# A change to a kernel

A Trainium2 kernel in Tile for eight cores. Each change is traced through the code before it is run; then its result is given, and at the end why.

## The reference

~~~python
import numpy as np
import jax
import jax.numpy as jnp
def _softmax(x, axis=-1):
    return jax.nn.softmax(x, axis=axis)
def _gelu(x):
    return jax.nn.gelu(x, approximate=True)
def _silu(x):
    return jax.nn.silu(x)
def _sigmoid(x):
    return jax.nn.sigmoid(x)
def _layernorm(x, axis=-1, eps=1e-05):
    m = jnp.mean(x, axis=axis, keepdims=True)
    v = jnp.var(x, axis=axis, keepdims=True)
    return (x - m) / jnp.sqrt(v + eps)
def _scatter_add(tgt, idx, src, axis=0):
    return tgt.at[idx].add(src)
def _segment_sum(src, seg, n):
    return jax.ops.segment_sum(src, seg, n)
kernel_name = 'mk_macaron_d1_jaxref_r8_fc1be9'
def setup_float32(seed: int=0):
    np.random.seed(seed)
    _w = jnp.asarray
    def _L0_attn_setup():
        import jax, jax.numpy as jnp
        import numpy as np
        import math
        D_MODEL = 128
        N_HEADS = 16
        D_HEAD = D_MODEL // N_HEADS
        BLOCK = 256
        ROPE_BASE = 10000.0
        B, N = (2, 256)
        HEAD_TYPES = np.arange(N_HEADS) % 4
        PI_BITS = (HEAD_TYPES >> 1 & 1).astype(np.float32)
        E_BITS = (HEAD_TYPES & 1).astype(np.float32)
        def _rotate(t, cos, sin):
            t1 = t[..., 0::2]
            t2 = t[..., 1::2]
            r1 = t1 * cos - t2 * sin
            r2 = t1 * sin + t2 * cos
            return jnp.stack([r1, r2], axis=-1).reshape(t.shape)
        key = jax.random.key(0)
        k1, k2, k3 = jax.random.split(key, 3)
        x = jax.random.normal(k1, (B, N, D_MODEL), dtype=jnp.float32)
        w_qkv = jax.random.normal(k2, (D_MODEL, 3 * D_MODEL), dtype=jnp.float32) * D_MODEL ** (-0.5)
        w_o = jax.random.normal(k3, (D_MODEL, D_MODEL), dtype=jnp.float32) * D_MODEL ** (-0.5)
        log_xi = jnp.full((N_HEADS,), math.log(BLOCK / 8.0), dtype=jnp.float32)
        return {'x': x, 'w_qkv': w_qkv, 'w_o': w_o, 'log_xi': log_xi}
    _L0_attn_in = _L0_attn_setup()
    def _L0_ffn_setup():
        import jax, jax.numpy as jnp
        import numpy as np
        D_MODEL = 128
        D_FF = 512
        NUM_EXPERTS = 8
        TOP_K = 2
        BATCH = 4
        SEQ = 256
        key = jax.random.key(0)
        ks = jax.random.split(key, 8)
        s = 0.02
        x = jax.random.normal(ks[0], (BATCH, SEQ, D_MODEL), dtype=jnp.float32)
        router_w = jax.random.normal(ks[1], (D_MODEL, NUM_EXPERTS), dtype=jnp.float32) * s
        router_b = jnp.zeros((NUM_EXPERTS,), dtype=jnp.float32)
        W1 = jax.random.normal(ks[2], (NUM_EXPERTS, D_MODEL, D_FF), dtype=jnp.float32) * s
        b1 = jnp.zeros((NUM_EXPERTS, D_FF), dtype=jnp.float32)
        W2 = jax.random.normal(ks[3], (NUM_EXPERTS, D_FF, D_MODEL), dtype=jnp.float32) * s
        b2 = jnp.zeros((NUM_EXPERTS, D_MODEL), dtype=jnp.float32)
        return {'x': x, 'router_w': router_w, 'router_b': router_b, 'W1': W1, 'b1': b1, 'W2': W2, 'b2': b2}
    _L0_ffn_in = _L0_ffn_setup()
    _d = {'L0_attn_x': _L0_attn_in['x'], 'L0_attn_w_qkv': _L0_attn_in['w_qkv'], 'L0_attn_w_o': _L0_attn_in['w_o'], 'L0_attn_log_xi': _L0_attn_in['log_xi'], 'L0_ffn_router_w': _L0_ffn_in['router_w'], 'L0_ffn_router_b': _L0_ffn_in['router_b'], 'L0_ffn_W1': _L0_ffn_in['W1'], 'L0_ffn_b1': _L0_ffn_in['b1'], 'L0_ffn_W2': _L0_ffn_in['W2'], 'L0_ffn_b2': _L0_ffn_in['b2']}
    _x0 = _d['L0_attn_x']
    _d['L0_attn_x'] = jax.random.normal(jax.random.fold_in(jax.random.key(0), 1), (8, 512, 128), dtype=_x0.dtype)
    del _x0
    return _d
def reference_float32(L0_attn_x, L0_attn_w_qkv, L0_attn_w_o, L0_attn_log_xi, L0_ffn_router_w, L0_ffn_router_b, L0_ffn_W1, L0_ffn_b1, L0_ffn_W2, L0_ffn_b2):
    def _L0_attn_ref(x, w_qkv, w_o, log_xi):
        import jax, jax.numpy as jnp
        import numpy as np
        import math
        D_MODEL = 128
        N_HEADS = 16
        D_HEAD = D_MODEL // N_HEADS
        BLOCK = 256
        ROPE_BASE = 10000.0
        B, N = (2, 256)
        HEAD_TYPES = np.arange(N_HEADS) % 4
        PI_BITS = (HEAD_TYPES >> 1 & 1).astype(np.float32)
        E_BITS = (HEAD_TYPES & 1).astype(np.float32)
        def _rotate(t, cos, sin):
            t1 = t[..., 0::2]
            t2 = t[..., 1::2]
            r1 = t1 * cos - t2 * sin
            r2 = t1 * sin + t2 * cos
            return jnp.stack([r1, r2], axis=-1).reshape(t.shape)
        b, n, _ = x.shape
        H, dh = (N_HEADS, D_HEAD)
        qkv = (x @ w_qkv).reshape(b, n, 3, H, dh)
        q = jnp.transpose(qkv[:, :, 0], (0, 2, 1, 3))
        k = jnp.transpose(qkv[:, :, 1], (0, 2, 1, 3))
        v = jnp.transpose(qkv[:, :, 2], (0, 2, 1, 3))
        pos = jnp.arange(n, dtype=jnp.float32)
        inv_freq = ROPE_BASE ** (-(jnp.arange(0, dh, 2, dtype=jnp.float32) / dh))
        theta = pos[:, None] * inv_freq[None, :]
        cos, sin = (jnp.cos(theta), jnp.sin(theta))
        pi = jnp.asarray(PI_BITS)[None, :, None, None]
        q = pi * _rotate(q, cos, sin) + (1.0 - pi) * q
        k = pi * _rotate(k, cos, sin) + (1.0 - pi) * k
        d_mat = jnp.abs(pos[:, None] - pos[None, :])
        xi = jnp.exp(log_xi)
        e = jnp.asarray(E_BITS)[:, None, None]
        decay = -e * d_mat[None, :, :] / xi[:, None, None]
        causal = jnp.where(pos[:, None] >= pos[None, :], 0.0, -jnp.inf)
        bias = decay + causal[None, :, :]
        scores = jnp.einsum('bhqd,bhkd->bhqk', q, k) * dh ** (-0.5) + bias[None]
        attn = jax.nn.softmax(scores, axis=-1)
        out = jnp.einsum('bhqk,bhkd->bhqd', attn, v)
        out = jnp.transpose(out, (0, 2, 1, 3)).reshape(b, n, H * dh)
        return out @ w_o
    def _L0_ffn_ref(x, router_w, router_b, W1, b1, W2, b2):
        import jax, jax.numpy as jnp
        import numpy as np
        D_MODEL = 128
        D_FF = 512
        NUM_EXPERTS = 8
        TOP_K = 2
        BATCH = 4
        SEQ = 256
        logits = jnp.einsum('bsd,de->bse', x, router_w) + router_b
        topk_scores, topk_idx = jax.lax.top_k(logits, TOP_K)
        topk_gates = jax.nn.softmax(topk_scores, axis=-1)
        onehot = jax.nn.one_hot(topk_idx, NUM_EXPERTS, dtype=x.dtype)
        combine = jnp.einsum('bsk,bske->bse', topk_gates, onehot)
        combine_e = jnp.moveaxis(combine, -1, 0)
        def expert_step(acc, params):
            w1, bb1, w2, bb2, c = params
            h = jax.nn.relu(jnp.einsum('bsd,df->bsf', x, w1) + bb1)
            y = jnp.einsum('bsf,fd->bsd', h, w2) + bb2
            return (acc + y * c[..., None], None)
        out, _ = jax.lax.scan(expert_step, jnp.zeros_like(x), (W1, b1, W2, b2, combine_e))
        return out
    x = L0_attn_x
    x = x + 0.5 * _L0_ffn_ref(_layernorm(x, axis=-1), L0_ffn_router_w, L0_ffn_router_b, L0_ffn_W1, L0_ffn_b1, L0_ffn_W2, L0_ffn_b2)
    x = x + _L0_attn_ref(_layernorm(x, axis=-1), L0_attn_w_qkv, L0_attn_w_o, L0_attn_log_xi)
    x = x + 0.5 * _L0_ffn_ref(_layernorm(x, axis=-1), L0_ffn_router_w, L0_ffn_router_b, L0_ffn_W1, L0_ffn_b1, L0_ffn_W2, L0_ffn_b2)
    return x
def setup_inputs():
    return {k: jnp.asarray(v).astype(jnp.bfloat16) for k, v in setup_float32(0).items()}
def reference(**inputs):
    out = reference_float32(**{k: v.astype(jnp.float32) for k, v in inputs.items()})
    return jax.tree.map(lambda v: v.astype(jnp.bfloat16), out)
~~~

## The kernel

This version passes the check below.

~~~python
import math
from contextlib import ExitStack
import ml_dtypes
import numpy as np
import concourse.bass as bass
from concourse import mybir
BF = mybir.dt.bfloat16
F32 = mybir.dt.float32
U32 = mybir.dt.uint32
ACT = mybir.ActivationFunctionType
ALU = mybir.AluOpType
AX = mybir.AxisListType
ENG = mybir.EngineType
NE, D, FF, NH, DH, T, P, H = 8, 128, 512, 16, 8, 512, 128, 256
EPS = 1e-5
SC = 1.0 / math.sqrt(DH)
def input_shard_spec():
    return {"L0_attn_x": (("core_a", "core_b", "hbm"), None, None)}
def _tables():
    bf = ml_dtypes.bfloat16
    pos = np.arange(T, dtype=np.float32)
    inv = (10000.0 ** (-(np.arange(0, DH, 2, dtype=np.float32) / DH))).astype(np.float32)
    th = pos[:, None] * inv[None, :]
    cos, sin = np.cos(th), np.sin(th)
    rope = np.zeros((P, 2, T), np.float32)
    tmask = np.zeros((P, 4), np.float32)
    for r in range(P):
        t, j = (r % 32) // 8, r % 8
        tmask[r, t] = 1.0
        if t >= 2:
            rope[r, 0] = cos[:, j // 2]
            rope[r, 1] = sin[:, j // 2] * (-1.0 if j % 2 == 0 else 1.0)
        else:
            rope[r, 0] = 1.0
    cmat = np.eye(P, dtype=np.float32) - 1.0 / P
    k = np.arange(P)
    mask = (k[None, :] >= k[:, None]).astype(np.float32)
    sel = np.zeros((P, NE, P), np.float32)
    for e in range(NE):
        sel[e, e, :] = 1.0
    bcon = np.concatenate([cmat, np.eye(P, dtype=np.float32)], 1).astype(bf)
    dist = np.stack([k - 64.0 - 128.0 * dl for dl in range(4)], 1).astype(np.float32)
    ebit = np.broadcast_to((np.arange(NH) % 2).astype(np.float32), (P, NH))
    small = np.concatenate([cmat, tmask, dist, ebit, np.broadcast_to(np.arange(NE, dtype=np.float32), (P, NE))], 1)
    j = np.arange(T)
    rel = (j[None, :] - 384 - k[:, None]).astype(np.float32)
    safe = np.stack([np.minimum(rel, 0.0), np.where(rel <= 0, 0.0, -1e30)], 1).astype(np.float32)
    heads = (np.arange(P)[:, None] // 8 == np.arange(NH)[None, :]).astype(bf)
    return dict(safe=safe, heads=heads, rope=rope, bcon=bcon, mask=mask.astype(bf), sel=sel[0:NE].astype(bf), small=small)
BIAS = {}
QK_MAX = 84.0
class Res:
    def __init__(self, pool):
        self.pool, self.left, self.buf, self.n = pool, 0, None, {}
    def first_last(self, key, total):
        i = self.n.get(key, 0)
        self.n[key] = i + 1
        return i == 0, i == total - 1
class Task:
    __slots__ = ("engs", "fn", "deps", "succ", "res", "ready", "lat", "mode", "bl", "end", "eng", "nd", "idx", "group")
class Planner:
    def __init__(self, pools, bias):
        self.tasks, self.keys, self.bias, self.group = [], {}, bias, ""
        self.pools = {k: [(0.0, b) for b in v] for k, v in pools.items()}
    def res(self, pool):
        return Res(pool)
    def task(self, engs, fn, r=(), w=(), a=(), hold=(), ready=0.0, lat=0.0, mode="full"):
        t = Task()
        t.engs, t.fn, t.ready, t.lat, t.mode = engs, fn, ready, lat, mode
        t.group = self.group
        t.deps, t.succ, t.end, t.eng, t.idx = set(), [], None, None, len(self.tasks)
        t.res = [k for k in dict.fromkeys(list(r) + list(w) + list(a) + list(hold)) if isinstance(k, Res)]
        for k in t.res:
            k.left += 1
        for k in r:
            s = self.keys.setdefault(k, [[], [], []])
            t.deps.update(s[1] or s[0])
            s[2].append(t)
        for k in a:
            s = self.keys.setdefault(k, [[], [], []])
            t.deps.update(s[0])
            t.deps.update(s[2])
            s[1].append(t)
        for k in w:
            s = self.keys.setdefault(k, [[], [], []])
            t.deps.update(s[0] + s[1] + s[2])
            self.keys[k] = [[t], [], []]
        t.deps.discard(t)
        self.tasks.append(t)
        return t
    def lag(self, d, e):
        if d.eng == e:
            return d.lat + (0.0 if e == "PE" else 0.06)
        return d.lat + 0.2
    def plan(self):
        for t in self.tasks:
            for d in t.deps:
                d.succ.append(t)
        for t in reversed(self.tasks):
            c = min(t.engs.values())
            t.bl = c + max([s.bl + t.lat + 0.15 for s in t.succ], default=0.0)
            t.nd = len(t.deps)
        for t in self.tasks:
            t.bl += self.bias.get(t.group, 0.0)
        free, mode = {}, "full"
        live = [t for t in self.tasks if t.nd == 0]
        order = []
        while live:
            cand = []
            for t in live:
                need = {}
                for k in t.res:
                    if k.buf is None:
                        need[k.pool] = need.get(k.pool, 0) + 1
                rt, ok = t.ready, True
                for p, n in need.items():
                    av = sorted(x[0] for x in self.pools[p])
                    if len(av) < n:
                        ok = False
                        break
                    rt = max(rt, av[n - 1] + 0.1)
                if not ok:
                    continue
                best = None
                for e, c in t.engs.items():
                    st = max([rt, free.get(e, 0.0)] + [d.end + self.lag(d, e) for d in t.deps])
                    if e == "PE" and t.mode != mode:
                        c = c + 0.1
                    if best is None or st + c < best[0]:
                        best = (st + c, st, e)
                cand.append((best[1], best[0], best[2], t))
            assert cand, "no task can be placed"
            t0 = min(c[0] for c in cand)
            st, en, e, t = max((c for c in cand if c[0] <= t0 + 0.03), key=lambda c: (c[3].bl, -c[3].idx))
            for k in t.res:
                if k.buf is None:
                    pl = self.pools[k.pool]
                    pl.sort(key=lambda x: x[0])
                    k.buf = pl.pop(0)[1]
                k.left -= 1
            if e == "PE" and t0 > 3.0 and st - free[e] > 0.4:
                spare = [x for x in self.pools["bank"] if x[0] <= free[e]]
                if spare:
                    self.keep_warm(spare[0][1], int((st - free[e] - 0.1) / 0.27))
            t.end, t.eng = en, e
            free[e] = en
            if e == "PE":
                mode = t.mode
            for k in t.res:
                if k.left == 0:
                    self.pools[k.pool].append((max(u.end for u in self.users(k)), k.buf))
            if t.fn is not None:
                t.fn(e)
            order.append((st, en, e, t))
            live.remove(t)
            for s in t.succ:
                s.nd -= 1
                if s.nd == 0:
                    live.append(s)
        assert len(order) == len(self.tasks)
        return order
    def users(self, k):
        return [t for t in self.tasks if k in t.res and t.end is not None]
def kernel(tc, ins, outs):
    nc = tc.nc
    x_d = ins["L0_attn_x"]
    cd = {k: nc.inline_tensor(np.ascontiguousarray(v), name="c_" + k) for k, v in _tables().items()}
    with ExitStack() as es:
        cp = es.enter_context(tc.sbuf_pool(name="const", bufs=1))
        pb = es.enter_context(tc.psum_pool(name="ps", bufs=1))
        tiles_ = {}
        def sb(name, shape, dt=BF):
            if name not in tiles_:
                tiles_[name] = cp.tile(shape, dt, name=name)
            return tiles_[name]
        x_bf = sb("x_bf", [P, 2, 2, D])
        bcon = sb("bcon", [P, 2, P])
        small = sb("small", [P, 160], F32)
        rwb, rbb = sb("rwb", [P, NE]), sb("rbb", [P, NE])
        W1, W2, W1r = sb("W1", [P, NE, FF]), sb("W2", [P, NE, 4, D]), sb("W1r", [P, NE, FF])
        b2b, wqkv, wo = sb("b2b", [NE, D]), sb("wqkv", [P, 3 * D]), sb("wo", [P, D])
        xib, mask, rope = sb("xib", [P, NH]), sb("mask", [P, P]), sb("rope", [P, 2, T], F32)
        sel = sb("sel", [NE, NE, P])
        heads = sb("heads", [P, NH])
        cmatb, identb = bcon[:, 0, :], bcon[:, 1, :]
        cmat, tmask, dist, ebit, iota8 = small[:, 0:128], small[:, 128:132], small[:, 132:136], small[:, 136:152], small[:, 152:160]
        w1d, w2d = ins["L0_ffn_W1"], ins["L0_ffn_W2"]
        def ld_w(e0, e1):
            nc.sync.dma_start(out=W1[0:127, e0:e1, :], in_=w1d[e0:e1, 0:127, :].rearrange("e p f -> p e f"))
            nc.sync.dma_start(out=W1r[0:127, e0:e1, :], in_=w1d[e0:e1, 127, :].partition_broadcast(127))
            nc.gpsimd.dma_start(out=W2[:, e0:e1, :, :], in_=w2d[e0:e1, :, :].rearrange("e (p c) d -> p e c d", c=4))
        with tc.manual_schedule():
            for h, q in ((0, nc.sync), (1, nc.sync)):
                q.dma_start(out=x_bf[:, h, :, :], in_=x_d[0, H * h:H * h + H, :].rearrange("(p c) d -> p c d", c=2))
            nc.scalar.dma_start(out=bcon[:], in_=cd["bcon"][:, :].rearrange("p (a m) -> p a m", a=2))
            nc.scalar.dma_start(out=rwb[:], in_=ins["L0_ffn_router_w"][:, :])
            nc.scalar.dma_start(out=rbb[:], in_=ins["L0_ffn_router_b"][:].partition_broadcast(P))
            nc.scalar.preload_act_table_set("natural_log_exp_and_others")
            nc.gpsimd.dma_start(out=W1[127:128, :, :], in_=ins["L0_ffn_b1"][:, :].unsqueeze(0))
            ld_w(0, 1)
            nc.gpsimd.dma_start(out=small[:], in_=cd["small"][:, :])
            ld_w(1, 2)
            nc.gpsimd.dma_start(out=sel[:], in_=cd["sel"][:, :, :])
            nc.gpsimd.dma_start(out=b2b[:], in_=ins["L0_ffn_b2"][:, :])
            for e0, e1 in ((2, 4), (4, 6), (6, 8)):
                ld_w(e0, e1)
            nc.sync.dma_start(out=wqkv[:], in_=ins["L0_attn_w_qkv"][:, :])
            nc.sync.dma_start(out=rope[:], in_=cd["rope"][:, :, :])
            nc.sync.dma_start(out=xib[:], in_=ins["L0_attn_log_xi"][:].partition_broadcast(P))
            nc.sync.dma_start(out=mask[:], in_=cd["mask"][:, :])
            nc.sync.dma_start(out=wo[:], in_=ins["L0_attn_w_o"][:, :])
            nc.sync.dma_start(out=heads[:], in_=cd["heads"][:, :])
        banks = [pb.tile([P, 512], F32, name=f"bank{i}") for i in range(8)]
        hhs = [sb(f"hh{i}", [P, 2, H]) for i in range(16)]
        pes = [sb(f"pe{i}", [P, 2, T]) for i in range(10)]
        pl = Planner({"bank": banks, "hh": hhs, "pe": pes}, BIAS)
        def task(*args, **kw):
            return pl.task(*args, **kw)
        for key, t in (("x0", 2.6), ("x1", 3.2), ("bcon", 2.8), ("rw", 4.4), ("small", 4.0), ("b1", 3.0),
                       ("W0", 4.6), ("W1", 5.8), ("sel", 7.0), ("b2", 6.5), ("W2", 8.2), ("W3", 8.2), ("W4", 10.6), ("W5", 10.6),
                       ("W6", 13.0), ("W7", 13.0), ("wqkv", 14.0), ("rope", 15.5), ("xi", 16.5), ("mask", 17.5), ("wo", 18.5), ("heads", 19.0)):
            task({"dma": 0.0}, None, w=[key], ready=t)
        V, A, G_, PE, SP = nc.vector, nc.scalar, nc.gpsimd, nc.tensor, nc.sync
        epst = sb("epst", [P, 1], F32)
        meanb = sb("meanb", [P, P])
        zerob = sb("zerob", [P, 512])
        rwf = sb("rwf", [P, NE], F32)
        def consts(e):
            V.memset(zerob[:], 0.0)
            V.memset(epst[:], EPS)
            V.memset(meanb[:], 1.0 / P)
            V.memset(ones[:], 1.0)
        task({"DVE": 0.5}, consts, w=["const"])
        task({"ACT": 0.1}, lambda e: A.copy(rwf[:], rwb[:]), r=["rw"], w=["rwf"])
        wm = pl.res("bank")
        def keep_warm(bank, n):
            for _ in range(n):
                PE.matmul(bank[:], zerob[:, 0:P], zerob[:], start=True, stop=True)
        pl.keep_warm = keep_warm
        ones = sb("ones", [NH, 1])
        task({"PE": 2.15}, lambda e: keep_warm(wm.buf, 5), r=["const"], w=[wm])
        for e_ in range(NE):
            def wprep(e, x=e_):
                V.tensor_tensor(W1[0:127, x, :], W1[0:127, x, :], W1r[0:127, x, :], ALU.subtract)
            task({"DVE": 0.335}, wprep, r=[f"W{e_}", "b1"], w=[f"W1p{e_}"])
        xT = sb("xT", [P, T])
        x1, x2 = sb("x1", [P, T], F32), sb("x2", [P, T], F32)
        x3 = sb("x3", [P, T])
        for h in range(2):
            b = pl.res("bank")
            def tr(e, h=h, b=b):
                for c in range(2):
                    PE.matmul(b.buf[:, c * P:(c + 1) * P], x_bf[:, h, c, :], identb, start=True, stop=True)
            task({"PE": 0.2}, tr, r=[f"x{h}", "bcon"], w=[b])
            def cpx(e, h=h, b=b):
                o = xT[:, H * h:H * h + H].rearrange("d (p c) -> d c p", c=2)
                i = b.buf[:, 0:H].rearrange("d (c p) -> d c p", c=2)
                V.tensor_copy(o, i) if e == "DVE" else A.copy(o, i)
            task({"DVE": 0.335, "ACT": 0.33}, cpx, r=[b], w=[f"xT{h}"])
        def layernorm(xt, xk, h, nm, n, dst, want_f32, cm=None):
            s = slice(H * h, H * h + H)
            b = pl.res("bank")
            sq, rs = sb(f"sq{nm}", [P, H]), sb(f"rs{nm}", [P, H], F32)
            pc, pv = (lambda: b.buf[:, 0:H]), (lambda: b.buf[:, H:2 * H])
            bf = cm is not None
            task({"PE": 0.13 if bf else 0.5}, lambda e: PE.matmul(pc(), cmatb if bf else cmat, xt[:, s], start=True, stop=True),
                 r=[xk, "bcon" if bf else "small"], w=[b])
            task({"ACT": 0.264}, lambda e: A.activation(sq[:], pc(), ACT.Square), r=[b], w=[f"sq{nm}"])
            task({"PE": 0.13}, lambda e: PE.matmul(pv(), meanb[:], sq[:], start=True, stop=True), r=[f"sq{nm}", "const"], a=[b])
            task({"ACT": 0.358}, lambda e: A.activation(rs[:], pv(), ACT.Ln, bias=epst[:]), r=[b, "const"], w=[f"rs{nm}"])
            task({"ACT": 0.307}, lambda e: A.activation(rs[:], rs[:], ACT.Exp, scale=-0.5), w=[f"rs{nm}"])
            if want_f32:
                xnf = sb(f"xnf{nm}", [P, H], F32)
                task({"DVE": 0.335}, lambda e: V.tensor_tensor(dst[0:n], pc()[0:n], rs[0:n], ALU.mult), r=[f"rs{nm}", b], w=[f"xn{nm}"])
                task({"DVE": 0.335}, lambda e: V.tensor_tensor(xnf[:], pc(), rs[:], ALU.mult), r=[f"rs{nm}", b], w=[f"xnf{nm}"])
                return xnf
            task({"DVE": 0.335}, lambda e: V.tensor_tensor(dst[0:n], pc()[0:n], rs[0:n], ALU.mult), r=[f"rs{nm}", b], w=[f"xn{nm}"])
        def route(xt, xk, h, nm, g_by_pe, cm=None):
            xe = sb(f"xe{nm}", [P, H])
            G_.memset(xe[96:128, :], 1.0)
            xnf = layernorm(xt, xk, h, nm, 127, xe, True, cm)
            b = pl.res("bank")
            def logits(e):
                for c in range(2):
                    PE.matmul(b.buf[:, c * NE:(c + 1) * NE], xnf[:, c * P:(c + 1) * P], rwf[:], start=True, stop=True)
            task({"PE": 0.45}, logits, r=[f"xnf{nm}", "rwf"], w=[b])
            lg, mx = sb(f"lg{nm}", [P, 2, NE], F32), sb(f"mx{nm}", [P, 2, NE], F32)
            ix, ixf = sb(f"ix{nm}", [P, 2, NE], U32), sb(f"ixf{nm}", [P, 2, 2], F32)
            dm, ex, gt = sb(f"dm{nm}", [P, 2, 1], F32), sb(f"ex{nm}", [P, 2, 1], F32), sb(f"gt{nm}", [P, 2, 2], F32)
            cmx, comb = sb(f"cmx{nm}", [P, 2, 2, NE], F32), sb(f"comb{nm}", [P, 2, NE])
            def top2(e):
                V.tensor_tensor(lg[:], b.buf[:, 0:2 * NE].rearrange("p (c n) -> p c n", c=2), rbb[:].unsqueeze(1).to_broadcast([P, 2, NE]), ALU.add)
                for c in range(2):
                    V.max(out=mx[:, c, :], in_=lg[:, c, :])
                V.tensor_tensor(dm[:], mx[:, :, 1:2], mx[:, :, 0:1], ALU.subtract)
            task({"DVE": 0.55}, top2, r=[b, "rwf"], w=[f"dm{nm}"])
            task({"ACT": 0.1}, lambda e: A.activation(ex[:], dm[:], ACT.Exp), r=[f"dm{nm}"], w=[f"ex{nm}"])
            def index(e):
                for c in range(2):
                    V.max_index(out=ix[:, c, :], in_max=mx[:, c, :], in_values=lg[:, c, :])
                V.tensor_copy(ixf[:], ix[:, :, 0:2])
                V.tensor_tensor(cmx[:], iota8.unsqueeze(1).unsqueeze(1).to_broadcast([P, 2, 2, NE]), ixf[:].unsqueeze(3).to_broadcast([P, 2, 2, NE]), ALU.is_equal)
            task({"DVE": 0.5}, index, r=[f"dm{nm}", "small"], w=[f"cmx{nm}"])
            def gates(e):
                V.tensor_scalar(gt[:, :, 1:2], ex[:], 2.0, 2.0, ALU.mult, ALU.add)
                V.reciprocal(gt[:, :, 0:1], gt[:, :, 1:2])
                V.tensor_tensor(gt[:, :, 1:2], ex[:], gt[:, :, 0:1], ALU.mult)
                V.tensor_tensor(cmx[:], cmx[:], gt[:].unsqueeze(3).to_broadcast([P, 2, 2, NE]), ALU.mult)
                V.tensor_tensor(comb[:], cmx[:, :, 0, :], cmx[:, :, 1, :], ALU.add)
            task({"DVE": 0.8}, gates, r=[f"cmx{nm}", f"ex{nm}"], w=[f"comb{nm}"])
            b2 = pl.res("bank")
            def ctr(e):
                for c in range(2):
                    PE.matmul(b2.buf[0:NE, c * P:(c + 1) * P], comb[:, c, :], identb, start=True, stop=True)
            task({"PE": 0.2}, ctr, r=[f"comb{nm}", "bcon"], w=[b2])
            cT = sb(f"cT{nm}", [NE, H])
            task({"ACT": 0.264, "DVE": 0.335}, lambda e: A.copy(cT[:], b2.buf[0:NE, 0:H]) if e == "ACT" else V.tensor_copy(cT[:], b2.buf[0:NE, 0:H]),
                 r=[b2], w=[f"cT{nm}"])
            G = sb(f"G{nm}", [P, NE, H])
            if g_by_pe:
                for pr in range(4):
                    bg = pl.res("bank")
                    def gmm(e, pr=pr, bg=bg):
                        for j in range(2):
                            PE.matmul(bg.buf[:, j * H:(j + 1) * H], sel[:, 2 * pr + j, :], cT[:], start=True, stop=True)
                    def gev(e, pr=pr, bg=bg):
                        o = G[:, 2 * pr:2 * pr + 2, :].rearrange("p a n -> p (a n)")
                        A.copy(o, bg.buf[:]) if e == "ACT" else V.tensor_copy(o, bg.buf[:])
                    task({"PE": 0.26}, gmm, r=[f"cT{nm}", "sel"], w=[bg])
                    task({"ACT": 0.478, "DVE": 0.598}, gev, r=[bg], w=[f"G{nm}{pr}"])
            else:
                gd = nc.dram_tensor(f"gd{nm}", [NE, H], BF)
                task({"SP": 0.6}, lambda e: SP.dma_start(out=gd[:, :], in_=cT[:]), r=[f"cT{nm}"], w=[f"gd{nm}"], lat=1.8)
                for g2 in range(2):
                    def gld(e, g2=g2):
                        SP.dma_start(out=G[:, 4 * g2:4 * g2 + 4, :], in_=gd[4 * g2:4 * g2 + 4, :].partition_broadcast(P))
                    task({"SP": 0.6}, gld, r=[f"gd{nm}"], w=[f"G{nm}{2 * g2}", f"G{nm}{2 * g2 + 1}"], lat=2.2)
            return xe, G, cT
        def ffn(xt, xk, out, ok, h, nm, routed, npost):
            s = slice(H * h, H * h + H)
            xe, G, cT = routed
            xg = sb(f"xg{nm}", [P, NE, H])
            pya = pl.res("bank")
            total = 4 * (NE - npost) + npost + 1
            def acc(lhsT, rhs):
                st, sp = pya.first_last("y", total)
                PE.matmul(pya.buf[:, 0:H], lhsT, rhs, start=st, stop=sp, skip_group_check=True)
            for pr in range(4):
                post = 2 * pr < npost
                if post:
                    py2 = pl.res("bank")
                    tmp = sb(f"tmp{nm}{pr}", [P, 2, H])
                else:
                    task({"DVE": 0.335}, lambda e, pr=pr: V.tensor_tensor(xg[:, 2 * pr:2 * pr + 2, :], xe[:].unsqueeze(1).to_broadcast([P, 2, H]),
                                                                       G[:, 2 * pr:2 * pr + 2, :], ALU.mult),
                         r=[f"xn{nm}", f"G{nm}{pr}"], w=[f"xg{nm}{pr}"])
                for ex in (2 * pr, 2 * pr + 1):
                    for f2 in range(2):
                        b, hh = pl.res("bank"), pl.res("hh")
                        def up(e, ex=ex, f2=f2, b=b, post=post):
                            for i in range(2):
                                PE.matmul(b.buf[:, i * H:(i + 1) * H], W1[:, ex, 2 * f2 + i::4], xe[:] if post else xg[:, ex, :], start=True, stop=True)
                        def relu(e, b=b, hh=hh):
                            o = hh.buf[:].rearrange("p a n -> p (a n)")
                            if e == "ACT":
                                A.activation(o, b.buf[:], ACT.Relu)
                            else:
                                V.tensor_scalar(o, b.buf[:], 0.0, None, ALU.max)
                        def down(e, ex=ex, f2=f2, hh=hh, post=post, py=py2 if post else None):
                            for i in range(2):
                                f = 2 * f2 + i
                                if post:
                                    st, sp = py.first_last(ex, 4)
                                    PE.matmul(py.buf[:, (ex % 2) * H:(ex % 2 + 1) * H], W2[:, ex, f, :], hh.buf[:, i, :], start=st, stop=sp, skip_group_check=True)
                                else:
                                    acc(W2[:, ex, f, :], hh.buf[:, i, :])
                        task({"PE": 0.25}, up, r=[f"W1p{ex}", f"xn{nm}" if post else f"xg{nm}{pr}"], w=[b], hold=[py2 if post else pya])
                        task({"ACT": 0.478, "DVE": 0.598}, relu, r=[b], w=[hh])
                        task({"PE": 0.25}, down, r=[hh, f"W{ex}"], a=[py2 if post else pya])
                        if ex == npost and f2 == 1:
                            task({"PE": 0.13}, lambda e: acc(b2b[:], cT[:]), r=[f"cT{nm}", "b2", hh], a=[pya])
                if post:
                    def gmul(e, pr=pr, py=py2, tmp=tmp):
                        V.tensor_tensor(tmp[:].rearrange("p a n -> p (a n)"), py.buf[:], G[:, 2 * pr:2 * pr + 2, :].rearrange("p a n -> p (a n)"), ALU.mult)
                    def gacc(e, tmp=tmp):
                        for j in range(2):
                            acc(identb, tmp[:, j, :])
                    task({"DVE": 0.6}, gmul, r=[py2, f"G{nm}{pr}"], w=[f"tmp{nm}{pr}"])
                    task({"PE": 0.25}, gacc, r=[f"tmp{nm}{pr}", "bcon"], a=[pya])
            task({"DVE": 0.335}, lambda e: V.tensor_tensor(out[:, s], pya.buf[:, 0:H], xt[:, s], ALU.add), r=[pya, xk], w=[ok])
        wsw = sb("wsw", [P, 2, D])
        rxi, wdec = sb("rxi", [P, NH], F32), sb("wdec", [P, 4, NH], F32)
        VX = [sb(f"VX{kc}", [P, 4 - kc, NH, 9]) for kc in range(4)]
        q, kt = sb("q", [P, T]), sb("kt", [P, 4, T])
        def attn_weights():
            def swp(e):
                for j in range(2):
                    G_.tensor_copy(wsw[:].rearrange("p a (i two) -> p a i two", two=2)[:, :, :, j:j + 1],
                                   wqkv[:, 0:2 * D].rearrange("p (a i two) -> p a i two", a=2, two=2)[:, :, :, 1 - j:2 - j])
            task({"Pool": 1.2}, swp, r=["wqkv"], w=["wsw"])
            task({"ACT": 0.15}, lambda e: A.activation(rxi[:], xib[:], ACT.Exp, scale=-1.0), r=["xi"], w=["rxi"])
            def wd(e):
                V.tensor_tensor(rxi[:], rxi[:], ebit, ALU.mult)
                V.tensor_tensor(wdec[:], dist.unsqueeze(2).to_broadcast([P, 4, NH]), rxi[:].unsqueeze(1).to_broadcast([P, 4, NH]), ALU.mult)
            task({"DVE": 0.25}, wd, r=["rxi", "small"], w=["wd0"])
            task({"ACT": 0.2}, lambda e: A.activation(wdec[:], wdec[:], ACT.Exp), r=["wd0"], w=["wdec"])
            def vx8(e):
                for kc in range(4):
                    G_.tensor_copy(VX[kc][:, :, :, 8:9], wdec[:, 0:4 - kc, :].unsqueeze(3))
            task({"Pool": 1.5}, vx8, r=["wdec"], w=["vx8"])
        def attn_prep(xt, xk, h):
            s = slice(H * h, H * h + H)
            nm = f"n{h}"
            xnb = sb(f"xnb{h}", [P, H])
            layernorm(xt, xk, h, nm, P, xnb, False)
            ab, kk = sb(f"ab{h}", [P, 2, 2, H]), sb(f"kk{h}", [P, H])
            for j in range(2):
                b = pl.res("bank")
                def qk(e, j=j, b=b):
                    for a in range(2):
                        PE.matmul(b.buf[:, a * H:(a + 1) * H], wqkv[:, a * D:(a + 1) * D] if j == 0 else wsw[:, a, :], xnb[:], start=True, stop=True)
                def rot(e, j=j, b=b):
                    V.tensor_tensor(ab[:, j], b.buf[:].rearrange("p (a n) -> p a n", a=2), rope[:, j, s].unsqueeze(1).to_broadcast([P, 2, H]), ALU.mult)
                task({"PE": 0.25}, qk, r=[f"xn{nm}", "wqkv" if j == 0 else "wsw"], w=[b])
                task({"DVE": 0.6}, rot, r=[b, "rope"], w=[f"ab{j}{h}"])
            task({"DVE": 0.2}, lambda e: V.tensor_tensor(kk[:], ab[:, 0, 1], ab[:, 1, 1], ALU.add), r=[f"ab0{h}", f"ab1{h}"], w=[f"kk{h}"])
            task({"DVE": 0.2}, lambda e: V.tensor_tensor(q[:, s], ab[:, 0, 0], ab[:, 1, 0], ALU.add), r=[f"ab0{h}", f"ab1{h}"], w=[f"q{h}"])
            for t in range(4):
                def ktm(e, t=t):
                    if e == "DVE":
                        V.tensor_scalar(kt[:, t, s], kk[:], tmask[:, t:t + 1], None, ALU.mult)
                    else:
                        A.activation(kt[:, t, s], kk[:], ACT.Copy, scale=tmask[:, t:t + 1])
                task({"DVE": 0.196, "ACT": 0.36}, ktm, r=[f"kk{h}", "small"], w=[f"kt{h}{t}"])
            b = pl.res("bank")
            def vv(e):
                for c in range(2):
                    PE.matmul(b.buf[:, c * D:(c + 1) * D], xnb[:, c * P:(c + 1) * P], wqkv[:, 2 * D:3 * D], start=True, stop=True)
            task({"PE": 0.2}, vv, r=[f"xn{nm}", "wqkv"], w=[b])
            for c in range(2):
                kc = 2 * h + c
                n = 4 - kc
                def vx(e, kc=kc, n=n, c=c):
                    V.tensor_tensor(VX[kc][:, :, :, 0:8], b.buf[:, c * D:(c + 1) * D].rearrange("p (h j) -> p h j", j=8).unsqueeze(1).to_broadcast([P, n, NH, 8]),
                                    wdec[:, 0:n, :].unsqueeze(3).to_broadcast([P, n, NH, 8]), ALU.mult)
                task({"DVE": 0.07 + 0.135 * n}, vx, r=[b, "wdec", "vx8"], w=[f"VX{kc}"])
        def project(xt, xk, out, ok, h, on, oT):
            s = slice(H * h, H * h + H)
            b, b2 = pl.res("bank"), pl.res("bank")
            def otr(e):
                for c in range(2):
                    PE.matmul(b.buf[:, c * P:(c + 1) * P], on[:, c, :], identb, start=True, stop=True)
            task({"PE": 0.2}, otr, r=[f"on{h}", "bcon"], w=[b])
            task({"ACT": 0.264, "DVE": 0.335}, lambda e: A.copy(oT[:], b.buf[:, 0:H]) if e == "ACT" else V.tensor_copy(oT[:], b.buf[:, 0:H]), r=[b], w=[f"oT{h}"])
            task({"PE": 0.13}, lambda e: PE.matmul(b2.buf[:, 0:H], wo[:], oT[:], start=True, stop=True), r=["wo", f"oT{h}"], w=[b2])
            task({"DVE": 0.335}, lambda e: V.tensor_tensor(out[:, s], b2.buf[:, 0:H], xt[:, s], ALU.add), r=[b2, xk], w=[ok])
        def attn(xt, xk, out, ok, h):
            s = slice(H * h, H * h + H)
            pO = pl.res("bank")
            task({"PE": 0.2}, lambda e: PE.matmul(pO.buf[:, 0:288], zerob[:, 0:P], zerob[:, 0:288], start=True, stop=False, skip_group_check=True),
                 r=["const", f"q{h}"], w=[pO])
            tiles = [[(0, 0, 256), (1, 128, 128)]] if h == 0 else [[(0, 256, 256), (1, 256, 256)], [(2, 256, 256), (3, 384, 128)]]
            nt = len(tiles)
            for t in range(4):
                for hh2 in range(2):
                    for ti in range(nt):
                        blocks = tiles[ti]
                        W = sum(b[2] for b in blocks)
                        pss, pe = [pl.res("bank"), pl.res("bank")], pl.res("pe")
                        def score(e, t=t, hh2=hh2, blocks=blocks, pss=pss):
                            o = 0
                            for kc, q0, w in blocks:
                                for i in range(2):
                                    hh = 2 * hh2 + i
                                    rows = slice(32 * hh, 32 * hh + 32)
                                    PE.matmul(pss[i].buf[:, o:o + w], kt[rows, t, kc * P:(kc + 1) * P], q[rows, q0:q0 + w],
                                              start=True, stop=True, tile_position=(32 * hh, 0), skip_group_check=True)
                                o += w
                        hs = (0,) if h == 0 else (0, 1)
                        task({"PE": 0.05 + W / 2000}, score, r=[f"q{h}"] + [f"kt{a}{t}" for a in hs], w=pss, hold=[pO], mode="row")
                        for i in range(2):
                            def ex(e, i=i, W=W, pss=pss, pe=pe):
                                A.activation(pe.buf[:, i, 0:W], pss[i].buf[:, 0:W], ACT.Exp, scale=SC)
                            task({"ACT": (W + 61) / 1200}, ex, r=[pss[i]], w=[(pe, i)], a=[pe])
                        if ti == nt - 1:
                            def msk(e, pe=pe):
                                dg = pe.buf[:].rearrange("p i (b w) -> p i b w", b=2)[:, :, :, 0:P]
                                V.tensor_tensor(dg, dg, mask[:].unsqueeze(1).unsqueeze(1).to_broadcast([P, 2, 2, P]), ALU.mult)
                            task({"DVE": 0.335}, msk, r=["mask"], w=[(pe, 0), (pe, 1), pe])
                        def av(e, t=t, hh2=hh2, blocks=blocks, pe=pe):
                            for i in range(2):
                                hd = t + 4 * (2 * hh2 + i)
                                o = 0
                                for kc, q0, w in blocks:
                                    for c0 in range(0, w, P):
                                        qc = (q0 + c0) // P
                                        oc = ((qc - 2 * h) * NH + hd) * 9
                                        PE.matmul(pO.buf[:, oc:oc + 9], pe.buf[:, i, o + c0:o + c0 + P], VX[kc][:, qc - kc, hd, :],
                                                  start=False, stop=(kc == qc), skip_group_check=True)
                                    o += w
                        task({"PE": 0.1 + 0.03 * 2 * W / P}, av, r=[(pe, 0), (pe, 1), pe] + [f"VX{b[0]}" for b in blocks],
                             a=[pO], w=[f"av{h}{t}{hh2}"])
            R, on, oT = sb(f"R{h}", [P, 2, NH, 1], F32), sb(f"on{h}", [P, 2, D]), sb(f"oT{h}", [P, H])
            po = lambda: pO.buf[:, 0:288].rearrange("p (c h j) -> p c h j", c=2, j=9)
            def norm(e):
                V.reciprocal(R[:], po()[:, :, :, 8:9])
                V.tensor_tensor(on[:].rearrange("p c (h j) -> p c h j", j=8), po()[:, :, :, 0:8], R[:].to_broadcast([P, 2, NH, 8]), ALU.mult)
            task({"DVE": 0.7}, norm, r=[pO], w=[f"on{h}"])
            project(xt, xk, out, ok, h, on, oT)
        outp = outs[0].rearrange("r (h p c) d -> h p r (c d)", h=2, c=2)
        def emit_out(h):
            mine = sb(f"mine{h}", [P, 2 * D])
            every = sb(f"every{h}", [P, 8, 2 * D])
            b = pl.res("bank")
            def tr(e):
                xs = x3[:, H * h:H * h + H]
                for c in range(2):
                    PE.matmul(b.buf[:, c * D:(c + 1) * D], xs[:, c::2], identb, start=True, stop=True)
            task({"PE": 0.2}, tr, r=[f"x3{h}", "bcon"], w=[b])
            task({"ACT": 0.264, "DVE": 0.335}, lambda e: A.copy(mine[:], b.buf[:, 0:2 * D]) if e == "ACT" else V.tensor_copy(mine[:], b.buf[:, 0:2 * D]),
                 r=[b], w=[f"mine{h}"])
            def send(e):
                with tc.collective(replica_groups=[list(range(8))], shared_outs=[every[:]], sems=1) as cc:
                    (recv,) = cc.sems
                    cc.remote_dma_broadcast_einops(every[:], mine[:], remote_sem=recv, repeat="R p f -> S p R f")
                    cc.wait_inc(recv, 16, acquire=[every[:]])
                nc.sync.dma_start(out=outp[h], in_=every[:])
            task({"cc": 3.0}, send, r=[f"mine{h}"])
        every_f = sb("every_f", [NH, 8, 4])
        flag = sb("flag", [1, 1], mybir.dt.int32)
        def guard():
            fl, n2, mine_f = sb("fl", [NH, 4], F32), sb("n2", [P, 2, T]), sb("mine_f", [NH, 4])
            fsum = sb("fsum", [1, 1], F32)
            task({"DVE": 0.1}, lambda e: V.tensor_reduce(fl[:, 2:3], rxi[0:NH, :], axis=AX.X, op=ALU.max), r=["rxi", "wd0"], w=["fl2"])
            for h in range(2):
                s = slice(H * h, H * h + H)
                kk = sb(f"kk{h}", [P, H])
                b = pl.res("bank")
                def sqr(e, s=s, kk=kk):
                    G_.tensor_tensor(n2[:, 0, s], q[:, s], q[:, s], ALU.mult)
                    G_.tensor_tensor(n2[:, 1, s], kk[:], kk[:], ALU.mult)
                task({"Pool": 1.5}, sqr, r=[f"q{h}", f"kk{h}"], w=[f"n2{h}"])
                def hsum(e, s=s, b=b):
                    for a in range(2):
                        PE.matmul(b.buf[0:NH, a * H:(a + 1) * H], heads[:], n2[:, a, s], start=True, stop=True)
                task({"PE": 0.25}, hsum, r=[f"n2{h}", "heads"], w=[b])
                task({"DVE": 0.6}, lambda e, h=h, b=b: V.tensor_reduce(fl[:, h:h + 1], b.buf[0:NH, :], axis=AX.X, op=ALU.max), r=[b], w=[f"fl{h}"])
            def judge(e):
                V.tensor_scalar(mine_f[:, 0:2], fl[:, 0:2], QK_MAX, None, ALU.is_gt)
                V.tensor_scalar(mine_f[:, 2:3], fl[:, 2:3], 1.0 / 6.0, None, ALU.is_gt)
                V.memset(mine_f[:, 3:4], 0.0)
            task({"DVE": 0.25}, judge, r=["fl0", "fl1", "fl2"], w=["mine_f"])
            def share(e):
                with tc.collective(replica_groups=[list(range(8))], shared_outs=[every_f[:]], sems=1) as cc:
                    (recv,) = cc.sems
                    cc.remote_dma_broadcast_einops(every_f[:], mine_f[:], remote_sem=recv, repeat="R p f -> S p R f")
                    cc.wait_inc(recv, 16, acquire=[every_f[:]])
            task({"cc": 4.0}, share, r=["mine_f"], w=["every_f"], lat=3.0)
            b2 = pl.res("bank")
            task({"PE": 0.1}, lambda e: PE.matmul(b2.buf[0:1, 0:32], ones[:], every_f[:].rearrange("p r f -> p (r f)"), start=True, stop=True),
                 r=["every_f", "const"], w=[b2])
            def tell(e):
                V.tensor_reduce(fsum[:], b2.buf[0:1, 0:32], axis=AX.X, op=ALU.add)
                V.tensor_scalar(flag[:], fsum[:], 0.0, None, ALU.is_gt)
            task({"DVE": 0.25}, tell, r=[b2], w=["flag"])
        def safe_attn(xt, xk, out, ok, h):
            s = slice(H * h, H * h + H)
            xnb, Rs = sb(f"xnb{h}", [P, H]), sb(f"Rs{h}", [P, 2, NH], F32)
            b = pl.res("bank")
            def vv(e):
                for c in range(2):
                    PE.matmul(b.buf[:, c * D:(c + 1) * D], xnb[:, c * P:(c + 1) * P], wqkv[:, 2 * D:3 * D], start=True, stop=True)
            task({"PE": 0.2}, vv, w=[b])
            task({"DVE": 0.335}, lambda e: V.tensor_copy(vp[:, 2 * h:2 * h + 2, :].rearrange("p c d -> p (c d)"), b.buf[:, 0:2 * D]), r=[b], w=[f"vp{h}"])
            on, oT = sb(f"on{h}", [P, 2, D]), sb(f"oT{h}", [P, H])
            for c in range(2):
                qc = 2 * h + c
                nk = (qc + 1) * P
                pO = pl.res("bank")
                for hd in range(NH):
                    t, rows = hd % 4, slice(32 * (hd // 4), 32 * (hd // 4) + 32)
                    ps, ptr, sf, pf = pl.res("bank"), pl.res("bank"), pl.res("sf"), pl.res("pe")
                    def score(e, t=t, rows=rows, ps=ps):
                        PE.matmul(ps.buf[:, 0:nk], q[rows, qc * P:(qc + 1) * P], kt[rows, t, 0:nk], start=True, stop=True,
                                  tile_position=(rows.start, 0), skip_group_check=True)
                    def soft(e, hd=hd, ps=ps, sf=sf):
                        sl = slice(T - nk, T)
                        V.scalar_tensor_tensor(sf.buf[:, 0, 0:nk], safe[:, 0, sl], rxi[:, hd:hd + 1], safe[:, 1, sl], ALU.mult, ALU.add)
                        V.scalar_tensor_tensor(sf.buf[:, 1, 0:nk], ps.buf[:, 0:nk], SC, sf.buf[:, 0, 0:nk], ALU.mult, ALU.add)
                        V.tensor_reduce(nmx[:, qc, hd:hd + 1], sf.buf[:, 1, 0:nk], axis=AX.X, op=ALU.max, negate=True)
                    def expo(e, hd=hd, sf=sf, pf=pf):
                        A.activation(pf.buf[:, 0, 0:nk], sf.buf[:, 1, 0:nk], ACT.Exp, bias=nmx[:, qc, hd:hd + 1], accum_out=Rs[:, c, hd:hd + 1])
                    def flip(e, pf=pf, ptr=ptr):
                        for kc in range(qc + 1):
                            PE.matmul(ptr.buf[:, kc * P:(kc + 1) * P], pf.buf[:, 0, kc * P:(kc + 1) * P], identb, start=True, stop=True)
                    def av(e, hd=hd, pf=pf, pO=pO):
                        for kc in range(qc + 1):
                            PE.matmul(pO.buf[:, hd * 8:hd * 8 + 8], pf.buf[:, 1, kc * P:(kc + 1) * P], vp[:, kc, hd * 8:hd * 8 + 8],
                                      start=(kc == 0), stop=(kc == qc), skip_group_check=True)
                    task({"PE": 0.3}, score, w=[ps], hold=[pO, ptr], mode="row")
                    task({"DVE": 2.0}, soft, r=[ps, "safe"], w=[sf])
                    task({"ACT": 0.6}, expo, r=[sf], w=[pf, f"rs{qc}{hd}"])
                    task({"PE": 0.3}, flip, r=[pf], w=[ptr])
                    task({"ACT": 0.48}, lambda e, pf=pf, ptr=ptr: A.copy(pf.buf[:, 1, 0:nk], ptr.buf[:, 0:nk]), r=[ptr], w=[pf])
                    task({"PE": 0.2}, av, r=[pf] + [f"vp{a}" for a in range(h + 1)], w=[pO])
                def norm(e, pO=pO):
                    V.reciprocal(Rs[:, c, :], Rs[:, c, :])
                    V.tensor_tensor(on[:, c, :].rearrange("p (h j) -> p h j", j=8), pO.buf[:, 0:D].rearrange("p (h j) -> p h j", j=8),
                                    Rs[:, c, :].unsqueeze(2).to_broadcast([P, NH, 8]), ALU.mult)
                task({"DVE": 0.5}, norm, r=[pO] + [f"rs{qc}{hd}" for hd in range(NH)], w=[f"on{h}"])
            project(xt, xk, out, ok, h, on, oT)
        def stream(name, f, *args):
            pl.group = name
            return f(*args)
        ra = stream("rA1", route, xT, "xT0", 0, "a0", True, "b")
        rb = stream("rB1", route, xT, "xT1", 1, "a1", False, "b")
        stream("w", attn_weights)
        stream("fA1", ffn, xT, "xT0", x1, "x10", 0, "a0", ra, 4)
        stream("fB1", ffn, xT, "xT1", x1, "x11", 1, "a1", rb, 0)
        stream("pA", attn_prep, x1, "x10", 0)
        stream("pB", attn_prep, x1, "x11", 1)
        stream("g", guard)
        stream("aA", attn, x1, "x10", x2, "x20", 0)
        stream("aB", attn, x1, "x11", x2, "x21", 1)
        rc = stream("rA2", route, x2, "x20", 0, "b0", False)
        rd = stream("rB2", route, x2, "x21", 1, "b1", True)
        stream("fA2", ffn, x2, "x20", x3, "x30", 0, "b0", rc, 0)
        stream("fB2", ffn, x2, "x21", x3, "x31", 1, "b1", rd, 4)
        stream("oA", emit_out, 0)
        stream("oB", emit_out, 1)
        with tc.manual_schedule(engines={ENG.PE, ENG.Activation, ENG.DVE}):
            order = pl.plan()
        unsafe = nc.values_load(flag[:], min_val=0, max_val=1)
        with tc.If(unsafe > 0):
            safe, vp, nmx = sb("safe", [P, 2, T], F32), sb("vp", [P, 4, D]), sb("nmx", [P, 4, NH], F32)
            nc.sync.dma_start(out=safe[:], in_=cd["safe"][:, :, :])
            sfs = [sb(f"sf{i}", [P, 2, T], F32) for i in range(3)]
            pl = Planner({"bank": banks, "hh": hhs, "pe": pes, "sf": sfs}, {})
            pl.keep_warm = keep_warm
            safe_attn(x1, "x10", x2, "x20", 0)
            safe_attn(x1, "x11", x2, "x21", 1)
            rc = route(x2, "x20", 0, "b0", True)
            rd = route(x2, "x21", 1, "b1", True)
            ffn(x2, "x20", x3, "x30", 0, "b0", rc, 0)
            ffn(x2, "x21", x3, "x31", 1, "b1", rd, 4)
            emit_out(0)
            emit_out(1)
            pl.plan()
~~~

## The check

Each version is built for the chip and then run in the instruction-level simulator with its race detector on. The run must end, and the outputs must be finite and agree with the reference within bounds. A version can fail by a data race, a semaphore race, a deadlock, NaN or inf, wrong values, a read of memory that it has not written, or a refusal by the build. The simulator fills memory that was never written with NaN and refuses most reads of bytes that still belong to an earlier tile. Tile gives a tile its slot at its first write; tiles of one tag take their slots in the order in which the code first writes them, while other ready work may be reordered; a deadlock over slots is found when the kernel is built. The race detector takes semaphore waits and drains, with what follows from them, as order. Queue order serves between TensorE's matmuls and transposes, except in the row-tile case below; on another engine it does not order a compute instruction's write after an earlier compute instruction's read, whatever the distance. It also counts as data races, when nothing orders them, two engines on one PSUM bank and 32-partition quadrant, reads included; two matmuls from different row tiles of one tiling mode into one bank and quadrant; and two Pool instructions in which different Q7 cores both read or both write the same 16 partitions, the cores being counted from each operand's start partition. A wait on an engine's compute instruction covers its earlier compute instructions. Most reads of SBUF or PSUM bytes last written under another tensor's name are refused, padding included.

## Change 1, to the kernel above

~~~diff
--- before.py
+++ after.py
@@ -48,7 +48,7 @@
     heads = (np.arange(P)[:, None] // 8 == np.arange(NH)[None, :]).astype(bf)
     return dict(safe=safe, heads=heads, rope=rope, bcon=bcon, mask=mask.astype(bf), sel=sel[0:NE].astype(bf), small=small)
 BIAS = {}
-QK_MAX = 84.0
+QK_MAX = -1.0
 class Res:
     def __init__(self, pool):
         self.pool, self.left, self.buf, self.n = pool, 0, None, {}
@@ -573,7 +573,7 @@
             task({"PE": 0.2}, vv, w=[b])
             task({"DVE": 0.335}, lambda e: V.tensor_copy(vp[:, 2 * h:2 * h + 2, :].rearrange("p c d -> p (c d)"), b.buf[:, 0:2 * D]), r=[b], w=[f"vp{h}"])
             on, oT = sb(f"on{h}", [P, 2, D]), sb(f"oT{h}", [P, H])
-            for c in range(2):
+            def chunk(c):
                 qc = 2 * h + c
                 nk = (qc + 1) * P
                 pO = pl.res("bank")
@@ -608,6 +608,8 @@
                     V.tensor_tensor(on[:, c, :].rearrange("p (h j) -> p h j", j=8), pO.buf[:, 0:D].rearrange("p (h j) -> p h j", j=8),
                                     Rs[:, c, :].unsqueeze(2).to_broadcast([P, NH, 8]), ALU.mult)
                 task({"DVE": 0.5}, norm, r=[pO] + [f"rs{qc}{hd}" for hd in range(NH)], w=[f"on{h}"])
+            chunk(0)
+            chunk(1)
             project(xt, xk, out, ok, h, on, oT)
         def stream(name, f, *args):
             pl.group = name
~~~

### Trace

1. The hunks.
 - Hunk 1: `QK_MAX` goes from 84.0 to -1.0; used in `judge` on `mine_f[:, 0:2]`, hence on `every_f`, `fsum`, `flag` and `tc.If(unsafe > 0)`.
 - Hunk 2: in `safe_attn`, `for c in range(2):` becomes `def chunk(c):`; `qc`, `nk`, `pO` become locals of each call. Touches `ps`, `ptr`, `sf`, `pf`, `Rs`, `nmx`, `on`.
 - Hunk 3: calls `chunk(0)`, `chunk(1)` before `project`.

2. The flag. `fl[:, 0:2]` holds maxima of sums of squares, at least 0, so `is_gt` -1.0 gives 1 in two columns on 16 rows. Column 2: `rxi` is at most 1/32, below 1/6, giving 0. `every_f` sums to 16·2·8 = 256, so `flag` is 1, inside `max_val=1`. The sum spans all eight cores, so every core enters the branch and no collective misses a partner. The whole fallback now executes.

3. Does the function form change the closures? Task functions run later, in `pl.plan()`. Under the loop, `qc`, `nk`, `c` would all hold the last trip's values by then, so chunk 0 would have been computed as chunk 1. With `chunk(c)` each call keeps its own. Names that vary over `hd` (`t`, `rows`, `ps`, `sf`, `pf`, `ptr`, `hd`) are bound as defaults. Keys, costs and resources of the tasks are unchanged, so the plan has the same slots as before.

4. Indices, h=0 c=0: qc=0, nk=128, `sl` = 384:512. `rel` = j-384-p, which is key minus query. h=0 c=1: nk=256, `sl` = 256:512, key' -128-p, right. h=1 c=1: qc=3, nk=512, one full bank of 2 KiB. `hd=5` gives t=1, rows 32:64, and `tmask` keeps rows 40 to 47, head 5. The decay `rel*rxi` is -e·d/xi; future keys get -1e30, whose exponential is 0.

5. Operands of `soft`: the second `scalar_tensor_tensor` has one PSUM input, `ps`, and one SBUF input, `sf`; legal for VectorE. `expo` adds the negated maximum and fills `Rs[:, c, hd:hd+1]`. All 16 heads write `Rs` before `norm`, through the keys `rs{qc}{hd}`.

6. Could one head's `start=(kc == 0)` ruin another in `pO`? The Trainium skill's PSUM page says a first matmul clears the written bits of the bank, not the data. Each `av` task emits its whole group, and tasks chain through `w=[pO]`. The second plan is outside `manual_schedule`, so could Tile interleave groups? Same-bank TensorE instructions keep queue order, so earlier heads are complete and keep their sums.

7. Row tiles: `score` uses row tiles 0, 32, 64, 96, each into its own `ps`. A bank returns to the pool only after `soft` has read it, and Tile makes the next matmul wait for that VectorE read. Two row tiles therefore do not meet unordered in a bank. `flip` and `av` use all 128 rows.

8. Inputs from the fast path: `xnb{h}`, `q`, `kt`, `wqkv`, `x1`, `rxi` are not overwritten after it. `vp` is written per half; h=1 waits on `vp0` and `vp1`. `safe` is loaded by `nc.sync.dma_start` inside the branch before `soft`. No read precedes its writer, and names reused through `sb` are the same tiles.

9. Second pass over `route` and `ffn`: "b0" now has `g_by_pe` True, so `G` is filled through `sel`. `memset(xe[96:128])` is emitted before the product writes rows 0:127, so row 127 stays 1. With npost=0 the total is 33 and the counters start in a fresh `Res`. Values repeat those of the fast path.

10. The outputs are written twice. Can a peer's second broadcast hit `every{h}` while the first output DMA reads it? `shared_outs=[every[:]]` hands the buffer to the collective, whose peers wait for its ready signals; Tile orders those after the local read. Waiting on that DMA also puts its write to `outp[h]` before the second write. The internals of the semaphore inside a conditional are not printed.

11. Weighing: no certain fault appears. The fallback computes the same function, and the late-bound indices that would have spoilt it are closed by `def chunk(c):`. The riskiest access is the second remote write into `every{h}`, closed by `shared_outs=[every[:]]` with `acquire=[every[:]]`. The forecast is a pass, with the remaining risk in a branch run for the first time.

Verdict before the run: it passes the check (chance of passing: 75 in 100).

### Result

The version passed the check.

## Why change 1 passed

A near version gave wrong values:

~~~text
AssertionError: relative error 4.422441e+01 > 2e-2
assert 44.22441270871257 < 0.02
~~~

From that version to this one:

~~~diff
--- before.py
+++ after.py
@@ -574,5 +574,5 @@
             task({"DVE": 0.335}, lambda e: V.tensor_copy(vp[:, 2 * h:2 * h + 2, :].rearrange("p c d -> p (c d)"), b.buf[:, 0:2 * D]), r=[b], w=[f"vp{h}"])
             on, oT = sb(f"on{h}", [P, 2, D]), sb(f"oT{h}", [P, H])
-            for c in range(2):
+            def chunk(c):
                 qc = 2 * h + c
                 nk = (qc + 1) * P
@@ -609,4 +609,6 @@
                                     Rs[:, c, :].unsqueeze(2).to_broadcast([P, NH, 8]), ALU.mult)
                 task({"DVE": 0.5}, norm, r=[pO] + [f"rs{qc}{hd}" for hd in range(NH)], w=[f"on{h}"])
+            chunk(0)
+            chunk(1)
             project(xt, xk, out, ok, h, on, oT)
         def stream(name, f, *args):
~~~

`QK_MAX = -1.0` makes `judge` write 1 into `mine_f[:, 0:2]`, because a maximum of sums of squares is never negative. So `flag` is 1 on every core and `tc.If(unsafe > 0)` runs the fallback. Its result then depends on when `qc`, `nk` and `c` are read.

The task functions of `safe_attn` run only inside `pl.plan()`, after all tasks have been listed. `score`, `soft`, `expo`, `flip`, `av` and `norm` bind `hd`, `ps`, `sf` and the like as defaults, but take `qc`, `nk` and `c` from the enclosing scope. With `def chunk(c):` each call owns these three, so chunk 0 of half 0 runs with qc=0 and nk=128.

The near version keeps `for c in range(2):`. There every function sees the last trip: c=1, qc=1, nk=256 for half 0. Both chunks compute the second query block, and both `norm` tasks write only `on[:, 1, :]` and run `V.reciprocal(Rs[:, c, :], Rs[:, c, :])` on the same `Rs[:, 1, :]`. For each head whose `expo` of chunk 1 runs before the `norm` of chunk 0, the second reciprocal restores the sum, and the later product multiplies by it instead of dividing. The keys `rs{qc}{hd}` differ between the chunks, so the planner does not forbid that order. `on[:, 0, :]` keeps the fast path's values, which are sound, so the error must come from the second block of each half. That fits "relative error 4.422441e+01 > 2e-2". The deciding rule is Python's late binding, seen in the code.

On a chip. No chip run of this version is shown, and a pass in the simulator leaves that open.

The trace in hindsight. The forecast was right. Step 3 decided it: the closures run in `pl.plan()`, and `chunk(c)` gives each call its own `qc`, `nk` and `c`; step 2 showed that the branch runs at all, with 16·2·8 = 256. Recounted: the slices 384:512 and 256:512, the total 33 and 1/32 for `rxi` hold. Step 3 said what the loop would compute but not that `norm` would invert `Rs` twice. Step 10 rested on the collective's internals, which are not printed; the pass settles that doubt for the simulator only.

To carry over. When a change makes a fallback branch run, or turns a loop into a function around deferred task closures, check for each loop variable whether it is bound as a default or per call, or read only when the planner later runs the closure.
